# A change to a kernel

A Trainium2 kernel in raw Bass. Each change is traced through the code before it is run; then its result is given, and at the end why.

## The inputs

From the reference program:

~~~python
kernel_name = 'mk_flamingo_gated_d1_seqx_r4_2f8323'
~~~

The reference program's inputs, by name, type and shape:

~~~text
x: float32 [16, 128, 1024]
ctx_4096: float32 [16, 128, 1024]
g_xattn: float32 [1]
g_ffn: float32 [1]
L0_xattn_Wq: float32 [1024, 1024]
L0_xattn_bq: float32 [1024]
L0_xattn_Wk: float32 [1024, 1024]
L0_xattn_bk: float32 [1024]
L0_ffn_A_w: float32 [512, 1024]
L0_ffn_B_w: float32 [1024, 512]
L0_ffn_Wq_w: float32 [16, 1024]
L0_ffn_keys: float32 [64, 16]
~~~

## The kernel

This version passes the check below. Parts that the changes do not touch are left out, as marked.

~~~python
import concourse.bass as bass
from concourse import mybir
from contextlib import ExitStack
class SelfSync:
    def __init__(self, eng, sem):
        self.eng, self.sem, self.n = eng, sem, 0
    def restart(self):
        self.eng.sem_clear(self.sem)
        self.n = 0
    def done(self, ins):
        self.n += 1
        ins.then_inc(self.sem, 1)
        self.eng.wait_ge(self.sem, self.n)
def gated_xattn_moe(nc, x, x_t, ctx, ctx_t, smalls, ident_d, wq_d, wk_d, a_t, b_t, router_w, keys_t, out):
    f32, f32r, i32 = mybir.dt.float32, mybir.dt.float32r, mybir.dt.int32
    ALU, ACT, AX = mybir.AluOpType, mybir.ActivationFunctionType, mybir.AxisListType
    P = 128
    T, D = x.shape
    KD = D // P
    GT = 512
    NG = T // GT
    JB = GT // P
    NT = T // P
    H2 = D // 2
    NB = b_t.shape[0]
    KB = NB // P
    NE = keys_t.shape[1]
    RANK = NB // NE
    RD = keys_t.shape[0]
    ZC = NB // 2 + NE // 2
    SCALE = float(D) ** -0.5
    SCALING = 32 / 16
    EPS = 1e-5
    LOW = -3e38
    MAGIC = float(0x5F3759DF)
    x1_d = nc.dram_tensor("x1_scratch", (T, D), f32, kind="Internal").ap()
    ctx_mgr = ExitStack()
    with ctx_mgr:
        def sem(name):
            return ctx_mgr.enter_context(nc.semaphore(name))
        def persistent(name, shape, dt):
            return ctx_mgr.enter_context(nc.sbuf_tensor(name, shape, dt))
# ... lines 43 to 45 left out
            def tensor(self, name, shape, dt):
                return self.stack.enter_context(nc.sbuf_tensor(name, shape, dt))
# ... lines 48 to 50 left out
        ident = persistent("ident", [P, P], f32)
        ones = persistent("ones", [P, P], f32)
        small = persistent("small", [P, 2 * KD + 2], f32)
        bq_c, bk_c = small[:, 0:KD], small[:, KD:2 * KD]
        tanh_g = persistent("tanh_g", [P, 2], f32)
        neg_mean_w = persistent("neg_mean_w", [P, KD], f32)
        bn = persistent("bn", [P, 12], f32)
        mv = persistent("mv", [P, 2], f32)
        uk = persistent("uk", [P, KD + 1], f32)
# ... lines 60 to 71 stand in the diff
        gate_scale = persistent("gate_scale", [P, 4], f32)
        acc_u = persistent("acc_u", [P, D], f32)
        v_bc = persistent("v_bc", [P, D], f32)
        r_m = Region()
        mt = r_m.tensor("mt", [P, 2, KD, D], f32r)
        r_1 = Region()
        wq = r_1.tensor("wq", [P, 2, KD, D], f32r)
        r_2 = Region()
# ... lines 80 to 86 left out
        bt = r_3.tensor("bt", [P, 2, KB, D], f32r)
        bt_raw1 = r_3.tensor("bt_raw1", [P, KB // 2, D], f32)
        rw = r_3.tensor("rw", [RD, D], f32)
        kt = r_3.tensor("kt", [RD, NE], f32)
        r_3.again(), r_2.again()
        cn = r_2.tensor("cn", [P, 2, D], f32r)
        at = r_2.tensor("at", [P, 2, P], f32r)
        c_bc = r_2.tensor("c_bc", [P, GT], f32)
        logits = r_2.tensor("logits", [P, 2, P], f32)
        probs = r_2.tensor("probs", [P, 2, P], f32)
        r_2.again(), r_1.again()
        gbuf = r_1.tensor("gbuf", [P, KD, GT], f32)
        xt = r_1.tensor("xt", [P, KD, GT], f32)
# ... lines 100 to 117 stand in the diff
        wq_in = [sem(f"wq_in{i}") for i in range(2)]
        wk_in = [sem(f"wk_in{i}") for i in range(2)]
        ones_set, tanh_done = sem("ones_set"), sem("tanh_done")
        mean_done, wq_hi, wq_lo = sem("mean_done"), sem("wq_hi"), sem("wq_lo")
        wk_hi, wk_lo, wk_used = sem("wk_hi"), sem("wk_lo"), sem("wk_used")
        mt_done, mt_hi, mt_lo = sem("mt_done"), sem("mt_hi"), sem("mt_lo")
        uv_ready, uv_done, uk_set, v_set = sem("uv_ready"), sem("uv_done"), sem("uk_set"), sem("v_set")
        ct_in = [sem(f"ct_in{i}") for i in range(2)]
        ct_hi, ct_lo = sem("ct_hi"), sem("ct_lo")
        g_done, g_set = sem("g_done"), sem("g_set")
        xt_in = sem("xt_in")
        x_in = [sem(f"x_in{i}") for i in range(JB)]
        c_in = [sem(f"c_in{i}") for i in range(JB)]
        c_done, sc_done, cb_set = sem("c_done"), sem("sc_done"), sem("cb_set")
        max_done, exp_done = sem("max_done"), sem("exp_done")
        at_done, at_hi, at_lo = sem("at_done"), sem("at_hi"), sem("at_lo")
# ... lines 134 to 144 stand in the diff
        o_done, fin_set = sem("o_done"), sem("fin_set")
        out_st = [sem(f"out_st{i}") for i in range(4)]
        dve_self = sem("dve_self")
        block = ctx_mgr.enter_context(nc.Block())
        def f(ap):
            return ap.bitcast(f32)
        @block.sync
        def _(sp):
            sp.dma_start(small[:], smalls).then_inc(const_in, 16)
            def load_wk(n):
                if n >= 2:
                    sp.wait_ge(wk_lo, n - 1)
# ... lines 157 to 159 left out
            for k in range(KD):
                if k >= 2:
                    sp.wait_ge(wq_lo, k - 1)
# ... lines 163 to 174 left out
            sp.wait_ge(mt_done, 16)
            def load_xt(g):
                sp.dma_start(xt[:], x_t[:, bass.ds(g * GT, GT)].rearrange("(k p) t -> p k t", p=P))\
                    .then_inc(xt_in, 16)
            def load_c(g, j):
                sp.dma_start(c_nat[:, j, :], ctx[bass.ds(g * GT + j * P, P), :]).then_inc(c_in[j], 16)
            def load_x(g, j):
                sp.dma_start(x_nat[:, j, :], x[bass.ds(g * GT + j * P, P), :]).then_inc(x_in[j], 16)
            for j in range(JB):
                load_c(0, j)
            load_xt(0)
            for h in range(2):
                sp.wait_ge(ct_lo, 4 * (h + 1))
# ... lines 188 to 239 stand in the diff
                sp.wait_ge(out_st[u], 16 * (NT // 4))
# ... lines 241 to 246 stand in the diff
            nc.scalar.activation(tanh_g[:], small[:, 2 * KD:2 * KD + 2], ACT.Tanh).then_inc(tanh_done, 1)
            def split_wk(n):
                act.wait_ge(wk_in[n % 2], 16 * (n // 2 + 1))
                if n >= 2:
                    act.wait_ge(wk_used, n - 1)
                nc.scalar.activation(wk[:, n % 2, 0, :], wk_raw[:, n % 2, :], ACT.Copy).then_inc(wk_hi, 1)
            def evac_mt(p, b):
                act.wait_ge(mt_done, 8 * p + b + 1)
                nc.scalar.activation(mt[:, 0, 4 * p + b // 2, (b % 2) * H2:(b % 2 + 1) * H2], ps[:, b, :],
                                     ACT.Copy).then_inc(mt_hi, 1)
            for k in range(KD):
                split_wk(k)
                act.wait_ge(mean_done, k + 1)
                nc.scalar.activation(wq[:, 0, k, :], wq_raw[:, k % 2, :], ACT.Identity,
                                     bias=neg_mean_w[:, k:k + 1]).then_inc(wq_hi, 1)
# ... lines 262 to 266 left out
            def split_ct(g, k):
                act.wait_ge(ct_in[k // 4], g * 16 + 16)
                nc.scalar.activation(ct[:, 0, k, :], ct_raw[:, k, :], ACT.Copy).then_inc(ct_hi, 1)
# ... lines 270 to 274 left out
            for b in range(8):
                evac_mt(1, b)
            def evac_g(g, i):
                act.wait_ge(g_done, g * KD + (i + 1))
                nc.scalar.activation(gbuf[:, i, :], ps[:, i % 2, :], ACT.Identity, bias=uk[:, i:i + 1])\
                    .then_inc(g_set, 1)
            act.wait_ge(uv_done, 1)
            nc.scalar.activation(uk[:], ps[:, 2, 0:KD + 1], ACT.Copy).then_inc(uk_set, 1)
# ... lines 283 to 335 stand in the diff
                    nc.scalar.activation(xnt[:, 0, 4 * h:4 * h + 4, :].rearrange("p k t -> p (k t)"),
                                         ps[:, 2 + h, :], ACT.Copy).then_inc(xt_hi, 1)
            def split_zt(s):
                act.wait_ge(zt_done, s + 1)
                nc.scalar.activation(zgt[:, 0, :, :].rearrange("p k t -> p (k t)"), ps[:, 4, :], ACT.Copy)\
                    .then_inc(zt_hi, 1)
# ... lines 342 to 363 stand in the diff
        @block.vector
        def _(dve):
# ... lines 366 to 387 stand in the diff
                vh = v_bc[:, half * H2:(half + 1) * H2]
                raw = wk_raw[:, n % 2, :]
                if k == 0:
                    nc.vector.tensor_scalar(vh, raw, bq_c[:, 0:1], None, ALU.mult).then_inc(dve_self, 1)
                else:
                    nc.vector.scalar_tensor_tensor(vh, raw, bq_c[:, k:k + 1], vh, ALU.mult, ALU.add)\
                        .then_inc(dve_self, 1)
                own.n += 1
                dve.wait_ge(wk_hi, n + 1)
                tt(wk[:, n % 2, 1, :], raw, f(wk[:, n % 2, 0, :]), ALU.subtract).then_inc(wk_lo, 1)
                dve.wait_ge(dve_self, own.n)
            def evac_mt(p, b):
                dve.wait_ge(mt_hi, 8 * p + b + 1)
                cols = slice((b % 2) * H2, (b % 2 + 1) * H2)
# ... lines 402 to 404 left out
            for k in range(KD):
                raw = wq_raw[:, k % 2, :]
# ... lines 407 to 428 left out
            def split_ct(g, k):
                dve.wait_ge(ct_hi, g * KD + (k + 1))
                tt(ct[:, 1, k, :], ct_raw[:, k, :], f(ct[:, 0, k, :]), ALU.subtract).then_inc(ct_lo, 1)
# ... lines 432 to 438 left out
                evac_mt(1, b)
            dve.wait_ge(uv_done, 1)
            own.done(nc.vector.tensor_copy(v_bc[:].rearrange("p (h n) -> p h n", h=2), ps[:, 5:7, :]))
            def c_column(g, j):
                dve.wait_ge(c_in[j], g * 16 + 16)
                if not (isinstance(g, int) and g == 0 and j == 0):
                    dve.wait_ge(c_done, g * JB + j)
                nc.vector.scalar_tensor_tensor(acc_u[:], c_nat[:, j, :], 1.0, v_bc[:], ALU.mult, ALU.mult,
# ... lines 447 to 516 stand in the diff
                    tt(xnt[:, 1, 4 * h:4 * h + 4, :].rearrange("p k t -> p (k t)"), ps[:, 2 + h, :],
                       f(xnt[:, 0, 4 * h:4 * h + 4, :]).rearrange("p k t -> p (k t)"), ALU.subtract)\
                        .then_inc(xt_lo, 1)
            def split_zt(s):
                dve.wait_ge(zt_hi, s + 1)
                tt(zgt[:, 1, :, :].rearrange("p k t -> p (k t)"), ps[:, 4, :],
                   f(zgt[:, 0, :, :]).rearrange("p k t -> p (k t)"), ALU.subtract).then_inc(zt_lo, 1)
            def gates(s, u):
                dve.wait_ge(z_done, s + 1)
# ... lines 526 to 528 left out
                nc.vector.tensor_scalar(neg_top[:], top8[:, 0:1], -1.0, None, ALU.mult).then_inc(top_done, 1)
# ... lines 530 to 533 left out
                own.done(nc.vector.scalar_tensor_tensor(gate[:], sc[:, 2, :], LOW, sc[:, 3, :], ALU.is_equal,
                                                        ALU.mult, accum_out=gate_sum[:, 0:1]))
                nc.vector.tensor_tensor(
                    zg[:].rearrange("p (c e r) -> p c e r", c=2, r=RANK),
                    ps[:, 0:2, 0:NB // 2].rearrange("p c (e r) -> p c e r", r=RANK),
                    gate[:].rearrange("p (c e) -> p c e", c=2).unsqueeze(3).to_broadcast([P, 2, NE // 2, RANK]),
                    ALU.mult).then_inc(zg_set, 1)
                own.done(nc.vector.reciprocal(gate_sum[:, 1:2], gate_sum[:, 0:1]))
                own.done(nc.vector.scalar_tensor_tensor(gate_scale[:, u:u + 1], gate_sum[:, 1:2], SCALING,
# ... lines 543 to 572 stand in the diff
            split_zt(NT - 1)
            finish(NT - 1, 3)
        @block.tensor
        def _(pe):
            HILO = ((0, 0), (0, 1), (1, 0))
            for p in range(2):
                for k in range(KD):
# ... lines 580 to 583 left out
                    for j in range(4):
                        for h in range(2):
# ... lines 586 to 588 left out
                            for q, (a, c) in enumerate(HILO):
                                last = nc.tensor.matmul(ps[:, b, :], wk[:, n % 2, a, j * P:(j + 1) * P],
# ... lines 591 to 599 left out
            def g_chunk(g, i):
                if not isinstance(g, int) or g > 0:
                    pe.wait_ge(g_set, g * KD + (i - 1))
                elif i >= 2:
                    pe.wait_ge(g_set, i - 1)
                else:
                    pe.wait_ge(mt_lo, 8 + i + 1)
                for k in range(KD):
                    if i == 0:
                        pe.wait_ge(ct_lo, g * KD + (k + 1))
                        if isinstance(g, int) and g == 0 and k >= 4:
                            pe.wait_ge(mt_lo, 8 + 2 * (k - 4) + 1)
                    for q, (a, c) in enumerate(HILO):
                        last = nc.tensor.matmul(ps[:, i % 2, :], mt[:, a, k, i * P:(i + 1) * P], ct[:, c, k, :],
                                                start=(k == 0 and q == 0), stop=(k == KD - 1 and q == 2))
                last.then_inc(g_done, 1)
# ... lines 616 to 618 left out
            pe.wait_ge(mt_lo, 16)
            for i in range(KD):
                nc.tensor.matmul(ps[:, 2, i:i + 1], acc_u[:, i * P:(i + 1) * P], ones[:, 0:1], start=True, stop=True)
            nc.tensor.matmul(ps[:, 2, KD:KD + 1], ones[:], kb_part[:], start=True, stop=True)
            for h in range(2):
                last = nc.tensor.matmul(ps[:, 5 + h, :], ones[:], v_bc[:, h * H2:(h + 1) * H2], start=True, stop=True)
            last.then_inc(uv_done, 1)
# ... lines 626 to 667 stand in the diff
                pe.wait_ge(xn_set, s + 1)
                for h in range(2):
                    for k in range(4):
# ... lines 671 to 687 stand in the diff
                    last = nc.tensor.transpose(ps[:, 4, k * P:(k + 1) * P], zg[:, k * P:(k + 1) * P], ident[:])
                last.then_inc(zt_done, 1)
# ... lines 690 to 696 stand in the diff
                    for q, (a, c) in enumerate(HILO):
                        for h in range(2):
# ... lines 699 to 716 stand in the diff
            experts_out(NT - 1)
def kernel(x, ctx_4096, g_xattn, g_ffn, L0_xattn_Wq, L0_xattn_bq, L0_xattn_Wk, L0_xattn_bk,
           L0_ffn_A_w, L0_ffn_B_w, L0_ffn_Wq_w, L0_ffn_keys):
    import numpy as np
    import concourse.bacc as bacc
    from concourse.bass_utils import run_bass_kernel_spmd
    B, S, D = x.shape
# ... lines 724 to 742 left out
~~~

## The check

Each version is built for the chip and then run in the instruction-level simulator with its race detector on. The run must end, and the outputs must be finite and agree with the reference within bounds. A version can fail by a data race, a semaphore race, a deadlock, NaN or inf, wrong values, a read of memory that it has not written, or a refusal by the build. The simulator fills memory that was never written with NaN and refuses most reads of bytes that still belong to an earlier tile.

## Change 1, to the kernel above

~~~diff
--- before.py
+++ after.py
@@ -60,12 +60,14 @@
         kb_part = persistent("kb_part", [P, 1], f32)
         kb_junk = persistent("kb_junk", [P, KD], f32)
         c_cols = persistent("c_cols", [P, JB], f32)
-        rstd = persistent("rstd", [P, 4], f32)
+        rs = persistent("rs", [P, 4, JB], f32)
+        rstd = rs[:, 0, 0:1]
+        mv2 = persistent("mv2", [P, JB, 2], f32)
+        ln2 = persistent("ln2", [P, 2, NT], f32)
         row_max = persistent("row_max", [P, 1], f32)
         neg_max = persistent("neg_max", [P, 2], f32)
         row_sum = persistent("row_sum", [P, 2], f32)
         att_scale = persistent("att_scale", [P, 2], f32)
-        nmr = persistent("nmr", [P, 1], f32)
         top8 = persistent("top8", [P, 16], f32)
         neg_top = persistent("neg_top", [P, 1], f32)
         gate_sum = persistent("gate_sum", [P, 2], f32)
@@ -100,18 +102,20 @@
         x_nat = r_1.tensor("x_nat", [P, JB, D], f32)
         c_nat = r_1.tensor("c_nat", [P, JB, D], f32)
         r_1.again()
-        x1 = r_1.tensor("x1", [P, 4, D], f32)
+        x1_3 = r_1.tensor("x1_3", [P, D], f32)
+        bt_raw0 = r_1.tensor("bt_raw0", [P, KB // 2, D], f32)
+        r_1.tensor("pad_g", [P, KD * GT - 3 * D], f32)
         xn = r_1.tensor("xn", [P, D], f32)
         xnt = r_1.tensor("xnt", [P, 2, KD, P], f32r)
         zg = r_1.tensor("zg", [P, NB], f32)
         gate = r_1.tensor("gate", [P, NE], f32)
         sc = r_1.tensor("sc", [P, 4, NE], f32)
-        r_1.tensor("pad", [P, 2 * KD * GT + JB * D - 4 * D - D - 2 * KD * P - NB - 5 * NE], f32)
+        r_1.tensor("pad_x", [P, KD * GT + JB * D - D - 2 * KD * P - NB - 5 * NE], f32)
         zgt = r_1.tensor("zgt", [P, 2, KB, P], f32r)
         r_1.again(), r_m.again()
         art = r_m.tensor("art", [P, 2, KD, 2, ZC], f32r)
         at_raw = r_m.tensor("at_raw", [P, KD, NB], f32)
-        bt_raw0 = r_m.tensor("bt_raw0", [P, KB // 2, D], f32)
+        x1 = [r_m.tensor(f"x1_{i}", [P, D], f32) for i in range(3)] + [x1_3]
         r_m.again()
         ps = ctx_mgr.enter_context(nc.psum_tensor("ps", [P, 8, 512], f32))
         const_in, ident_in, rk_in = sem("const_in"), sem("ident_in"), sem("rk_in")
@@ -134,11 +138,11 @@
         cn_hi, cn_lo = sem("cn_hi"), sem("cn_lo")
         att_done, x1_done = sem("att_done"), sem("x1_done")
         x1_st = [sem(f"x1_st{i}") for i in range(JB)]
-        a_in = sem("a_in")
+        a_in = [sem(f"a_in{i}") for i in range(2)]
         b_in = [sem(f"b_in{i}") for i in range(2)]
-        r_done, ab_hi, ab_lo = sem("r_done"), sem("ab_hi"), sem("ab_lo")
+        r_done, ar_hi, ar_lo, b_hi, b_lo = (sem(n) for n in ("r_done", "ar_hi", "ar_lo", "b_hi", "b_lo"))
         x1_in = [sem(f"x1_in{i}") for i in range(4)]
-        ln_done, xn_set = sem("ln_done"), sem("xn_set")
+        ln2_set, xn_set = sem("ln2_set"), sem("xn_set")
         xt_done, xt_hi, xt_lo = sem("xt_done"), sem("xt_hi"), sem("xt_lo")
         z_done, top_done, e_done, zg_set = sem("z_done"), sem("top_done"), sem("e_done"), sem("zg_set")
         zt_done, zt_hi, zt_lo = sem("zt_done"), sem("zt_hi"), sem("zt_lo")
@@ -188,52 +192,64 @@
                 load_ct(1, h)
             for j in range(JB):
                 load_x(0, j)
-            def group(g, more_ct, more):
+            def group(g, more_ct):
                 if more_ct:
                     for h in range(2):
                         sp.wait_ge(ct_lo, g * KD + (KD + 4 * (h + 1)))
                         load_ct(g + 2, h)
-                if more:
-                    sp.wait_ge(sc_done, g * JB + JB)
-                    load_xt(g + 1)
+                sp.wait_ge(sc_done, g * JB + JB)
+                load_xt(g + 1)
                 for j in range(JB):
-                    if more:
-                        sp.wait_ge(cn_lo, g * JB + (j + 1))
-                        load_c(g + 1, j)
+                    sp.wait_ge(cn_lo, g * JB + (j + 1))
+                    load_c(g + 1, j)
                     sp.wait_ge(x1_done, g * JB + (j + 1))
                     sp.dma_start(x1_d[bass.ds(g * GT + j * P, P), :], x_nat[:, j, :]).then_inc(x1_st[j], 16)
-                    if more and j >= 1:
+                    if j >= 1:
                         sp.wait_ge(x1_st[j - 1], g * 16 + 16)
                         load_x(g + 1, j - 1)
-                if more:
-                    sp.wait_ge(x1_st[JB - 1], g * 16 + 16)
-                    load_x(g + 1, JB - 1)
+                sp.wait_ge(x1_st[JB - 1], g * 16 + 16)
+                load_x(g + 1, JB - 1)
             with sp.Fori(0, NG - 2) as g:
-                group(g, True, True)
-            group(NG - 2, False, True)
+                group(g, True)
+            group(NG - 2, False)
+            def load_x1(t, slot):
+                sp.dma_start(x1[slot][:], x1_d[bass.ds(t * P, P), :]).then_inc(x1_in[slot], 16)
             sp.wait_ge(g_done, NG * KD)
-            sp.dma_start(at_raw[:], a_t.rearrange("(k p) n -> p k n", p=P)).then_inc(a_in, 16)
+            load_x1(0, 0)
+            for h in range(2):
+                sp.dma_start(at_raw[:, 4 * h:4 * h + 4, :],
+                             a_t[h * H2:(h + 1) * H2, :].rearrange("(k p) n -> p k n", p=P)).then_inc(a_in[h], 16)
             sp.dma_start(rw[:], router_w).then_inc(rk_in, 16)
             sp.dma_start(kt[:], keys_t).then_inc(rk_in, 16)
+            load_x1(1, 1)
+            sp.wait_ge(sc_done, NT)
             for h, raw in enumerate((bt_raw0, bt_raw1)):
                 sp.dma_start(raw[:], b_t[h * (NB // 2):(h + 1) * (NB // 2), :].rearrange("(k p) n -> p k n", p=P))\
                     .then_inc(b_in[h], 16)
-            def load_x1(t, slot):
-                sp.dma_start(x1[:, slot, :], x1_d[bass.ds(t * P, P), :]).then_inc(x1_in[slot], 16)
-            sp.wait_ge(sc_done, NT)
-            for t in range(4):
-                load_x1(t, t)
-            group(NG - 1, False, False)
+            load_x1(2, 2)
+            load_x1(3, 3)
+            def store_out(t, u):
+                sp.wait_ge(fin_set, t + 1)
+                sp.dma_start(out[bass.ds(t * P, P), :], x1[u][:]).then_inc(out_st[u], 16)
+            def next_tile(t, u, n):
+                sp.wait_ge(out_st[u], n)
+                load_x1(t + 4, u)
+            for j in range(JB):
+                sp.wait_ge(x1_done, (NG - 1) * JB + j + 1)
+                sp.dma_start(x1_d[(NG - 1) * GT + j * P:(NG - 1) * GT + (j + 1) * P, :], x_nat[:, j, :])\
+                    .then_inc(x1_st[j], 16)
+                if j >= 1:
+                    store_out(j - 1, j - 1)
+                    next_tile(j - 1, j - 1, 16)
             for j in range(JB):
                 sp.wait_ge(x1_st[j], 16 * NG)
-            def store_out(t, u):
-                sp.wait_ge(fin_set, t + 1)
-                sp.dma_start(out[bass.ds(t * P, P), :], x1[:, u, :]).then_inc(out_st[u], 16)
-            with sp.Fori(0, NT // 4 - 1) as i:
+            with sp.Fori(0, 2) as i:
                 for w in range(4):
-                    store_out(i * 4 + w, w)
-                    sp.wait_ge(out_st[w], i * 16 + 16)
-                    load_x1(i * 4 + (w + 4), w)
+                    u = (w + 3) % 4
+                    store_out(i * 4 + (w + 3), u)
+                    next_tile(i * 4 + (w + 3), u, i * 16 + 16 * ((w + 3) // 4 + 1))
+            store_out(NT - 5, 3)
+            next_tile(NT - 5, 3, 16 * (NT // 4 - 1))
             for t in range(NT - 4, NT):
                 store_out(t, t % 4)
             for u in range(4):
@@ -241,6 +257,21 @@
         @block.gpsimd
         def _(pool):
             pool.memset(ones[:], 1.0).then_inc(ones_set, 1)
+            def split_c(g, j):
+                pool.wait_ge(cn_hi, g * JB + (j + 1))
+                nc.gpsimd.tensor_tensor(cn[:, 1, :], c_nat[:, j, :], f(cn[:, 0, :]), ALU.subtract)\
+                    .then_inc(cn_lo, 1)
+            with pool.Fori(0, NG - 1) as g:
+                for j in range(JB):
+                    split_c(g, j)
+            split_c(NG - 1, 0)
+            for k in range(KB):
+                raw = (bt_raw0, bt_raw1)[k // (KB // 2)]
+                pool.wait_ge(b_hi, k + 1)
+                nc.gpsimd.tensor_tensor(bt[:, 1, k, :], raw[:, k % (KB // 2), :], f(bt[:, 0, k, :]), ALU.subtract)\
+                    .then_inc(b_lo, 1)
+            for j in range(1, JB):
+                split_c(NG - 1, j)
         @block.scalar
         def _(act):
             act.wait_ge(const_in, 16)
@@ -283,53 +314,52 @@
             act.wait_ge(uk_set, 1)
             for i in range(KD):
                 evac_g(0, i)
-            def group(g, more):
-                if more:
-                    act.wait_ge(g_done, g * KD + KD)
-                    for k in range(KD):
-                        split_ct(g + 1, k)
+            def exp(g, j):
+                act.wait_ge(max_done, g * JB + (j + 1))
+                nc.scalar.activation(probs[:, j % 2, :], logits[:, j % 2, :], ACT.Exp,
+                                     bias=neg_max[:, j % 2:j % 2 + 1], scale=SCALE,
+                                     accum_out=row_sum[:, j % 2:j % 2 + 1]).then_inc(exp_done, 1)
+            def split_at(g, j):
+                act.wait_ge(at_done, g * JB + (j + 1))
+                nc.scalar.activation(at[:, 0, :], ps[:, 7, j * P:(j + 1) * P], ACT.Copy).then_inc(at_hi, 1)
+            def split_c(g, j):
+                act.wait_ge(c_in[j], g * 16 + 16)
+                if j > 0:
+                    act.wait_ge(att_done, g * JB + j)
+                nc.scalar.activation(cn[:, 0, :], c_nat[:, j, :], ACT.Copy).then_inc(cn_hi, 1)
+            def group_head(g):
                 act.wait_ge(sc_done, g * JB + JB)
                 nc.scalar.activation(c_bc[:], ps[:, 3, :], ACT.Identity, bias=uk[:, KD:KD + 1]).then_inc(cb_set, 1)
-                def exp(j):
-                    act.wait_ge(max_done, g * JB + (j + 1))
-                    nc.scalar.activation(probs[:, j % 2, :], logits[:, j % 2, :], ACT.Exp,
-                                         bias=neg_max[:, j % 2:j % 2 + 1], scale=SCALE,
-                                         accum_out=row_sum[:, j % 2:j % 2 + 1]).then_inc(exp_done, 1)
-                exp(0)
+                split_c(g, 0)
+                exp(g, 0)
+            with act.Fori(0, NG - 1) as g:
+                act.wait_ge(g_done, g * KD + KD)
+                for k in range(KD):
+                    split_ct(g + 1, k)
+                group_head(g)
                 for j in range(JB):
-                    if more:
-                        evac_g(g + 1, 2 * j)
-                    act.wait_ge(at_done, g * JB + (j + 1))
-                    nc.scalar.activation(at[:, 0, :], ps[:, 4, j * P:(j + 1) * P], ACT.Copy).then_inc(at_hi, 1)
-                    act.wait_ge(c_in[j], g * 16 + 16)
-                    nc.scalar.activation(cn[:, 0, :], c_nat[:, j, :], ACT.Copy).then_inc(cn_hi, 1)
+                    evac_g(g + 1, 2 * j)
+                    split_at(g, j)
                     if j + 1 < JB:
-                        exp(j + 1)
-                    if more:
-                        evac_g(g + 1, 2 * j + 1)
-            with act.Fori(0, NG - 1) as g:
-                group(g, True)
-            group(NG - 1, False)
-            act.wait_ge(a_in, 16)
-            for k in range(0, KD, 2):
+                        exp(g, j + 1)
+                    evac_g(g + 1, 2 * j + 1)
+                    if j + 1 < JB:
+                        split_c(g, j + 1)
+            def split_a(k):
+                act.wait_ge(a_in[k // 4], 16)
                 for kk in (k, k + 1):
                     last = nc.scalar.activation(art[:, 0, kk, :, 0:NB // 2],
                                                 at_raw[:, kk, :].rearrange("p (c n) -> p c n", c=2), ACT.Copy)
-                last.then_inc(ab_hi, 1)
-            act.wait_ge(r_done, 1)
-            nc.scalar.activation(art[:, 0, :, :, NB // 2:ZC],
-                                 ps[:, 7, :].rearrange("p (k c e) -> p k c e", k=KD, c=2), ACT.Copy)\
-                .then_inc(ab_hi, 1)
-            def split_b():
-                for h, raw in enumerate((bt_raw0, bt_raw1)):
-                    act.wait_ge(b_in[h], 16)
-                    for k in range(KB // 2):
-                        nc.scalar.activation(bt[:, 0, h * (KB // 2) + k, :], raw[:, k, :], ACT.Copy)\
-                            .then_inc(ab_hi, 1)
-            def normalize(s, u):
-                act.wait_ge(ln_done, s + 1)
-                nc.scalar.activation(xn[:], x1[:, u, :], ACT.Identity, bias=nmr[:], scale=rstd[:, 0:1])\
-                    .then_inc(xn_set, 1)
+                last.then_inc(ar_hi, 1)
+            def split_b(k):
+                h = k // (KB // 2)
+                act.wait_ge(b_in[h], 16)
+                nc.scalar.activation(bt[:, 0, k, :], (bt_raw0, bt_raw1)[h][:, k % (KB // 2), :], ACT.Copy)\
+                    .then_inc(b_hi, 1)
+            def normalize(t, u, n):
+                act.wait_ge(x1_in[u], n)
+                nc.scalar.activation(xn[:], x1[u][:], ACT.Identity, bias=ln2[:, 1, bass.ds(t, 1)],
+                                     scale=ln2[:, 0, bass.ds(t, 1)]).then_inc(xn_set, 1)
             def split_xt(s):
                 for h in range(2):
                     act.wait_ge(xt_done, s * 2 + (h + 1))
@@ -342,22 +372,46 @@
             def exp_top(s):
                 act.wait_ge(top_done, s + 1)
                 nc.scalar.activation(sc[:, 3, :], sc[:, 0, :], ACT.Exp, bias=neg_top[:]).then_inc(e_done, 1)
-            normalize(0, 0)
+            last_g = NG - 1
+            act.wait_ge(ln2_set, NG - 1)
+            group_head(last_g)
+            normalize(0, 0, 16)
+            split_a(0)
             split_xt(0)
-            split_b()
-            normalize(1, 1)
-            exp_top(0)
-            split_xt(1)
-            def tile(s, u):
-                split_zt(s - 1)
-                normalize(s + 1, (u + 1) % 4)
+            split_at(last_g, 0)
+            for k in range(2, KD, 2):
+                split_a(k)
+            act.wait_ge(r_done, 1)
+            nc.scalar.activation(art[:, 0, :, :, NB // 2:ZC],
+                                 ps[:, 1, :].rearrange("p (k c e) -> p k c e", k=KD, c=2), ACT.Copy)\
+                .then_inc(ar_hi, 1)
+            exp(last_g, 1)
+            for s in range(JB):
+                if s >= 1:
+                    split_zt(s - 1)
+                    split_at(last_g, s)
+                    if s + 1 < JB:
+                        exp(last_g, s + 1)
+                normalize(s + 1, (s + 1) % 4, 16 * ((s + 1) // 4 + 1))
+                if s == 0:
+                    for k in range(KB):
+                        split_b(k)
+                if s + 1 < JB:
+                    split_c(last_g, s + 1)
                 exp_top(s)
                 split_xt(s + 1)
-            with act.Fori(0, 3) as i:
+            def tile(s, u, n):
+                split_zt(s - 1)
+                normalize(s + 1, u, n)
+                exp_top(s)
+                split_xt(s + 1)
+            with act.Fori(0, 2) as i:
                 for w in range(4):
-                    tile(i * 4 + (w + 1), (w + 1) % 4)
-            for s in range(NT - 3, NT - 1):
-                tile(s, s % 4)
+                    if w == 3:
+                        act.wait_ge(ln2_set, i + 3)
+                    tile(i * 4 + (w + 4), (w + 1) % 4, i * 16 + 16 * ((w + 5) // 4 + 1))
+            for s in range(NT - 4, NT - 1):
+                tile(s, (s + 1) % 4, 16 * ((s + 1) // 4 + 1))
             split_zt(NT - 2)
             exp_top(NT - 1)
             split_zt(NT - 1)
@@ -366,22 +420,23 @@
             own = SelfSync(dve, dve_self)
             def tt(out_, a, b, op):
                 return nc.vector.tensor_tensor(out_, a, b, op)
-            def row_stats(src):
+            def row_stats(src, to=mv[:]):
                 nc.vector.bn_stats(bn[:, 0:6], src[:, 0:H2])
                 own.done(nc.vector.bn_stats(bn[:, 6:12], src[:, H2:D]))
-                return nc.vector.bn_aggr(mv[:], bn[:])
-            def rstd_of_var():
-                y, v, a, b = (rstd[:, c:c + 1] for c in range(4))
-                own.done(nc.vector.tensor_scalar(v, mv[:, 1:2], EPS, None, ALU.add))
+                return nc.vector.bn_aggr(to, bn[:])
+            def rstd_of(var, w):
+                y, v, h, a = (rs[:, c, 0:w] for c in range(4))
+                nc.vector.tensor_scalar(h, var, -0.5, -0.5 * EPS, ALU.mult, ALU.add)
+                own.done(nc.vector.tensor_scalar(v, var, EPS, None, ALU.add))
                 own.done(nc.vector.tensor_scalar(a.bitcast(i32), v.bitcast(i32), 1, None, ALU.logical_shift_right))
                 own.done(nc.vector.tensor_scalar(y.bitcast(i32), a.bitcast(i32), -1.0, MAGIC, ALU.mult, ALU.add))
-                for _ in range(3):
-                    own.done(nc.vector.scalar_tensor_tensor(a, y, v, y, ALU.mult, ALU.mult))
-                    own.done(nc.vector.tensor_scalar(b, a, -0.5, 1.5, ALU.mult, ALU.add))
-                    last = tt(y, y, b, ALU.mult)
-                    if _ < 2:
-                        own.done(last)
-                return last
+                for step in range(3):
+                    if w == 1:
+                        own.done(nc.vector.scalar_tensor_tensor(a, y, h, y, ALU.mult, ALU.mult))
+                    else:
+                        own.done(tt(a, y, y, ALU.mult))
+                        own.done(tt(a, a, h, ALU.mult))
+                    own.done(nc.vector.scalar_tensor_tensor(y, a, 1.5, y, ALU.add, ALU.mult))
             def split_wk(n):
                 half, k = divmod(n, KD)
                 dve.wait_ge(wk_in[n % 2], 16 * (n // 2 + 1))
@@ -447,70 +502,60 @@
                                                accum_out=c_cols[:, j:j + 1]).then_inc(c_done, 1)
             for j in range(JB):
                 c_column(0, j)
-            def group(g, more):
-                if more:
-                    for k in range(KD):
-                        split_ct(g + 1, k)
-                def softmax_head(j):
-                    dve.wait_ge(x_in[j], g * 16 + 16)
-                    own.done(row_stats(x_nat[:, j, :]))
-                    own.done(rstd_of_var())
-                    if j == 0:
-                        dve.wait_ge(cb_set, g + 1)
-                    if j >= 2:
-                        dve.wait_ge(exp_done, g * JB + (j - 1))
-                    own.done(nc.vector.scalar_tensor_tensor(
-                        logits[:, j % 2, :], ps[:, 2, j * P:(j + 1) * P], rstd[:, 0:1],
-                        c_bc[:, j * P:(j + 1) * P], ALU.mult, ALU.add))
-                    own.done(nc.vector.tensor_reduce(row_max[:], logits[:, j % 2, :], AX.X, ALU.max))
-                    nc.vector.tensor_scalar(neg_max[:, j % 2:j % 2 + 1], row_max[:], -SCALE, None, ALU.mult)\
-                        .then_inc(max_done, 1)
-                softmax_head(0)
-                for j in range(JB):
-                    dve.wait_ge(exp_done, g * JB + (j + 1))
-                    own.done(nc.vector.reciprocal(att_scale[:, 0:1], row_sum[:, j % 2:j % 2 + 1]))
-                    own.done(tt(att_scale[:, 1:2], att_scale[:, 0:1], tanh_g[:, 0:1], ALU.mult))
-                    dve.wait_ge(at_hi, g * JB + (j + 1))
-                    tt(at[:, 1, :], ps[:, 4, j * P:(j + 1) * P], f(at[:, 0, :]), ALU.subtract).then_inc(at_lo, 1)
-                    dve.wait_ge(cn_hi, g * JB + (j + 1))
-                    tt(cn[:, 1, :], c_nat[:, j, :], f(cn[:, 0, :]), ALU.subtract).then_inc(cn_lo, 1)
-                    if j + 1 < JB:
-                        softmax_head(j + 1)
-                    if more and j >= 1:
-                        c_column(g + 1, j - 1)
-                    dve.wait_ge(att_done, g * JB + (j + 1))
-                    nc.vector.scalar_tensor_tensor(
-                        x_nat[:, j, :].rearrange("p (h n) -> p h n", h=2), ps[:, 5:7, :], att_scale[:, 1:2],
-                        x_nat[:, j, :].rearrange("p (h n) -> p h n", h=2), ALU.mult, ALU.add).then_inc(x1_done, 1)
-                if more:
-                    c_column(g + 1, JB - 1)
+            def softmax_head(g, j):
+                dve.wait_ge(x_in[j], g * 16 + 16)
+                own.done(row_stats(x_nat[:, j, :]))
+                rstd_of(mv[:, 1:2], 1)
+                if j == 0:
+                    dve.wait_ge(cb_set, g + 1)
+                if j >= 2:
+                    dve.wait_ge(exp_done, g * JB + (j - 1))
+                own.done(nc.vector.scalar_tensor_tensor(
+                    logits[:, j % 2, :], ps[:, 7, j * P:(j + 1) * P], rstd,
+                    c_bc[:, j * P:(j + 1) * P], ALU.mult, ALU.add))
+                own.done(nc.vector.tensor_reduce(row_max[:], logits[:, j % 2, :], AX.X, ALU.max))
+                nc.vector.tensor_scalar(neg_max[:, j % 2:j % 2 + 1], row_max[:], -SCALE, None, ALU.mult)\
+                    .then_inc(max_done, 1)
+            def split_at(g, j):
+                dve.wait_ge(at_hi, g * JB + (j + 1))
+                tt(at[:, 1, :], ps[:, 7, j * P:(j + 1) * P], f(at[:, 0, :]), ALU.subtract).then_inc(at_lo, 1)
+                own.done(nc.vector.reciprocal(att_scale[:, 0:1], row_sum[:, j % 2:j % 2 + 1]))
+                own.done(tt(att_scale[:, 1:2], att_scale[:, 0:1], tanh_g[:, 0:1], ALU.mult))
+            def add_attended(g, j, bank):
+                dve.wait_ge(att_done, g * JB + (j + 1))
+                xj = x_nat[:, j, :].rearrange("p (h n) -> p h n", h=2)
+                nc.vector.scalar_tensor_tensor(xj, ps[:, bank:bank + 2, :], att_scale[:, 1:2], xj,
+                                               ALU.mult, ALU.add).then_inc(x1_done, 1)
+                dve.wait_ge(x1_done, g * JB + (j + 1))
+                own.done(row_stats(x_nat[:, j, :], mv2[:, j, :]))
+            def group_norms(g):
+                rstd_of(mv2[:, :, 1], JB)
+                nc.vector.tensor_copy(ln2[:, 0, bass.ds(g * JB, JB)], rs[:, 0, :])
+                nc.vector.scalar_tensor_tensor(ln2[:, 1, bass.ds(g * JB, JB)], mv2[:, :, 0], -1.0, rs[:, 0, :],
+                                               ALU.mult, ALU.mult).then_inc(ln2_set, 1)
+                dve.wait_ge(ln2_set, g + 1)
             dve.wait_ge(tanh_done, 1)
             with dve.Fori(0, NG - 1) as g:
                 own.restart()
-                group(g, True)
+                for k in range(KD):
+                    split_ct(g + 1, k)
+                softmax_head(g, 0)
+                for j in range(JB):
+                    split_at(g, j)
+                    if j + 1 < JB:
+                        softmax_head(g, j + 1)
+                    if j >= 1:
+                        c_column(g + 1, j - 1)
+                    add_attended(g, j, 5)
+                c_column(g + 1, JB - 1)
+                group_norms(g)
             own.restart()
-            group(NG - 1, False)
-            for k in range(0, KD, 2):
-                dve.wait_ge(ab_hi, k // 2 + 1)
+            def split_a(k):
+                dve.wait_ge(ar_hi, k // 2 + 1)
                 for kk in (k, k + 1):
                     last = tt(art[:, 1, kk, :, 0:NB // 2], at_raw[:, kk, :].rearrange("p (c n) -> p c n", c=2),
                               f(art[:, 0, kk, :, 0:NB // 2]), ALU.subtract)
-                last.then_inc(ab_lo, 1)
-            dve.wait_ge(ab_hi, 5)
-            tt(art[:, 1, :, :, NB // 2:ZC], ps[:, 7, :].rearrange("p (k c e) -> p k c e", k=KD, c=2),
-               f(art[:, 0, :, :, NB // 2:ZC]), ALU.subtract).then_inc(ab_lo, 1)
-            def split_b():
-                for h, raw in enumerate((bt_raw0, bt_raw1)):
-                    for k in range(KB // 2):
-                        dve.wait_ge(ab_hi, 6 + h * (KB // 2) + k)
-                        tt(bt[:, 1, h * (KB // 2) + k, :], raw[:, k, :], f(bt[:, 0, h * (KB // 2) + k, :]),
-                           ALU.subtract).then_inc(ab_lo, 1)
-            def layer_norm(s, u, n):
-                dve.wait_ge(x1_in[u], n)
-                own.done(row_stats(x1[:, u, :]))
-                own.done(rstd_of_var())
-                nc.vector.scalar_tensor_tensor(nmr[:], mv[:, 0:1], -1.0, rstd[:, 0:1], ALU.mult, ALU.mult)\
-                    .then_inc(ln_done, 1)
+                last.then_inc(ar_lo, 1)
             def split_xt(s):
                 for h in range(2):
                     dve.wait_ge(xt_hi, s * 2 + (h + 1))
@@ -543,30 +588,44 @@
                                                         tanh_g[:, 1:2], ALU.mult, ALU.mult))
             def finish(s, u):
                 dve.wait_ge(o_done, s + 1)
-                xu = x1[:, u, :].rearrange("p (h n) -> p h n", h=2)
+                xu = x1[u][:].rearrange("p (h n) -> p h n", h=2)
                 nc.vector.scalar_tensor_tensor(xu, ps[:, 5:7, :], gate_scale[:, u:u + 1], xu, ALU.mult, ALU.add)\
                     .then_inc(fin_set, 1)
-            layer_norm(0, 0, 16)
+            last_g = NG - 1
+            softmax_head(last_g, 0)
+            split_a(0)
             split_xt(0)
-            split_b()
-            dve.wait_ge(xn_set, 1)
-            layer_norm(1, 1, 16)
-            gates(0, 0)
-            split_xt(1)
-            def tile(s, u, n):
+            split_at(last_g, 0)
+            for k in range(2, KD, 2):
+                split_a(k)
+            dve.wait_ge(ar_hi, KD // 2 + 1)
+            tt(art[:, 1, :, :, NB // 2:ZC], ps[:, 1, :].rearrange("p (k c e) -> p k c e", k=KD, c=2),
+               f(art[:, 0, :, :, NB // 2:ZC]), ALU.subtract).then_inc(ar_lo, 1)
+            softmax_head(last_g, 1)
+            for s in range(JB):
+                if s >= 1:
+                    split_zt(s - 1)
+                    split_at(last_g, s)
+                    if s + 1 < JB:
+                        softmax_head(last_g, s + 1)
+                add_attended(last_g, s, 2)
+                gates(s, s % 4)
+                split_xt(s + 1)
+                if s >= 1:
+                    finish(s - 1, (s - 1) % 4)
+            group_norms(last_g)
+            def tile(s, u):
                 split_zt(s - 1)
-                dve.wait_ge(xn_set, s + 1)
-                layer_norm(s + 1, (u + 1) % 4, n)
                 gates(s, u)
                 split_xt(s + 1)
                 finish(s - 1, (u - 1) % 4)
-            with dve.Fori(0, 3) as i:
+            with dve.Fori(0, 2) as i:
                 own.restart()
                 for w in range(4):
-                    tile(i * 4 + (w + 1), (w + 1) % 4, i * 16 + 16 * ((w + 2) // 4 + 1))
+                    tile(i * 4 + (w + 4), w)
             own.restart()
-            for s in range(NT - 3, NT - 1):
-                tile(s, s % 4, 16 * ((s + 1) // 4 + 1))
+            for s in range(NT - 4, NT - 1):
+                tile(s, s % 4)
             split_zt(NT - 2)
             gates(NT - 1, 3)
             finish(NT - 2, 2)
@@ -626,42 +685,43 @@
             for i in range(1, KD):
                 g_chunk(0, i)
             pe.wait_ge(ident_in, 16)
-            def group(g, more):
+            def scores(g):
                 pe.wait_ge(xt_in, g * 16 + 16)
                 pe.wait_ge(g_set, g * KD + KD)
                 for j in range(JB):
                     cols = slice(j * P, (j + 1) * P)
                     for k in range(KD):
-                        nc.tensor.matmul(ps[:, 2, cols], xt[:, k, cols], gbuf[:, k, cols],
+                        nc.tensor.matmul(ps[:, 7, cols], xt[:, k, cols], gbuf[:, k, cols],
                                          start=(k == 0), stop=(k == KD - 1))
                     pe.wait_ge(c_done, g * JB + (j + 1))
                     nc.tensor.matmul(ps[:, 3, cols], c_cols[:, j:j + 1].to_broadcast([P, P]), ident[:],
                                      start=True, stop=True).then_inc(sc_done, 1)
-                if more:
-                    g_chunk(g + 1, 0)
+            def transpose_probs(g, j):
+                pe.wait_ge(exp_done, g * JB + (j + 1))
+                nc.tensor.transpose(ps[:, 7, j * P:(j + 1) * P], probs[:, j % 2, :], ident[:]).then_inc(at_done, 1)
+            def attend(g, j, bank):
+                pe.wait_ge(at_lo, g * JB + (j + 1))
+                pe.wait_ge(cn_lo, g * JB + (j + 1))
+                for h in range(2):
+                    for q, (a, c) in enumerate(HILO):
+                        last = nc.tensor.matmul(ps[:, bank + h, :], at[:, a, :], cn[:, c, h * H2:(h + 1) * H2],
+                                                start=(q == 0), stop=(q == 2))
+                last.then_inc(att_done, 1)
+            with pe.Fori(0, NG - 1) as g:
+                scores(g)
+                g_chunk(g + 1, 0)
                 for j in range(JB):
-                    pe.wait_ge(exp_done, g * JB + (j + 1))
-                    nc.tensor.transpose(ps[:, 4, j * P:(j + 1) * P], probs[:, j % 2, :], ident[:])\
-                        .then_inc(at_done, 1)
-                    if more:
-                        g_chunk(g + 1, 2 * j + 1)
+                    transpose_probs(g, j)
+                    g_chunk(g + 1, 2 * j + 1)
                     if j > 0:
                         pe.wait_ge(x1_done, g * JB + j)
-                    pe.wait_ge(at_lo, g * JB + (j + 1))
-                    pe.wait_ge(cn_lo, g * JB + (j + 1))
-                    for h in range(2):
-                        for q, (a, c) in enumerate(HILO):
-                            last = nc.tensor.matmul(ps[:, 5 + h, :], at[:, a, :], cn[:, c, h * H2:(h + 1) * H2],
-                                                    start=(q == 0), stop=(q == 2))
-                    last.then_inc(att_done, 1)
-                    if more and j + 1 < JB:
+                    attend(g, j, 5)
+                    if j + 1 < JB:
                         g_chunk(g + 1, 2 * j + 2)
-            with pe.Fori(0, NG - 1) as g:
-                group(g, True)
-            group(NG - 1, False)
+            scores(NG - 1)
             pe.wait_ge(rk_in, 32)
             for k in range(KD):
-                last = nc.tensor.matmul(ps[:, 7, k * NE:(k + 1) * NE], rw[:, k * P:(k + 1) * P], kt[:],
+                last = nc.tensor.matmul(ps[:, 1, k * NE:(k + 1) * NE], rw[:, k * P:(k + 1) * P], kt[:],
                                         start=True, stop=True)
             last.then_inc(r_done, 1)
             def transpose_x(s):
@@ -671,17 +731,18 @@
                         c = 4 * h + k
                         last = nc.tensor.transpose(ps[:, 2 + h, k * P:(k + 1) * P], xn[:, c * P:(c + 1) * P], ident[:])
                     last.then_inc(xt_done, 1)
-            def experts_in(s, first=False):
-                for k in range(KD):
+            def experts_in(s, ks=range(KD), first=False):
+                for k in ks:
                     if k % 4 == 0:
                         pe.wait_ge(xt_lo, s * 2 + (k // 4 + 1))
                     if first and k == 0:
-                        pe.wait_ge(ab_lo, 5)
+                        pe.wait_ge(ar_lo, KD // 2 + 1)
                     for q, (a, c) in enumerate(HILO):
                         for h in range(2):
                             last = nc.tensor.matmul(ps[:, h, 0:ZC], xnt[:, a, k, :], art[:, c, k, h, :],
                                                     start=(k == 0 and q == 0), stop=(k == KD - 1 and q == 2))
-                last.then_inc(z_done, 1)
+                if ks[-1] == KD - 1:
+                    last.then_inc(z_done, 1)
             def transpose_z(s):
                 pe.wait_ge(zg_set, s + 1)
                 for k in range(KB):
@@ -690,7 +751,7 @@
             def experts_out(s, first=False):
                 pe.wait_ge(zt_lo, s + 1)
                 if first:
-                    pe.wait_ge(ab_lo, 5 + KB)
+                    pe.wait_ge(b_lo, KB)
                 else:
                     pe.wait_ge(fin_set, s)
                 for k in range(KB):
@@ -699,18 +760,26 @@
                             last = nc.tensor.matmul(ps[:, 5 + h, :], zgt[:, a, k, :], bt[:, c, k, h * H2:(h + 1) * H2],
                                                     start=(k == 0 and q == 0), stop=(k == KB - 1 and q == 2))
                 last.then_inc(o_done, 1)
+            last_g = NG - 1
             transpose_x(0)
-            experts_in(0, True)
-            transpose_x(1)
-            transpose_z(0)
-            def tile(s, first=False):
+            transpose_probs(last_g, 0)
+            for s in range(JB):
+                experts_in(s, range(KD // 2), first=(s == 0))
+                pe.wait_ge(xt_lo, s * 2 + 2)
+                attend(last_g, s, 2)
+                experts_in(s, range(KD // 2, KD))
+                pe.wait_ge(x1_done, last_g * JB + s + 1)
+                transpose_x(s + 1)
+                if s >= 1:
+                    experts_out(s - 1, first=(s == 1))
+                if s + 1 < JB:
+                    transpose_probs(last_g, s + 1)
+                transpose_z(s)
+            with pe.Fori(JB, NT - 1) as s:
                 experts_in(s)
                 transpose_x(s + 1)
-                experts_out(s - 1, first)
+                experts_out(s - 1)
                 transpose_z(s)
-            tile(1, True)
-            with pe.Fori(2, NT - 1) as s:
-                tile(s)
             experts_in(NT - 1)
             experts_out(NT - 2)
             transpose_z(NT - 1)
~~~

### Trace

1. Hunks, in order.
 - Buffers: `rs`, `mv2`, `ln2` replace `rstd`, `nmr`. `x1` becomes three tensors in `r_m` plus `x1_3` in `r_1`; `bt_raw0` moves to `r_1`.
 - Semaphores: `a_in` is split in two, `ab_*` becomes `ar_*`/`b_*`, `ln2_set` replaces `ln_done`.
 - Sync queue: last group unrolled and mixed with `load_x1`, `store_out`, `next_tile`.
 - Gpsimd: takes the lo halves of `cn` and `bt`.
 - Scalar: `split_c` moves, `normalize` reads `ln2`, last group interleaved with tiles 0 to 3.
 - Vector: new `rstd_of`, `add_attended`, `group_norms`; row statistics taken from `x_nat` after the addition.
 - Tensor: scores and transposes share bank 7, router product in bank 1, last attend in banks 2 and 3.

2. Sizes. `"p (k c e) -> p k c e", k=KD` over 512 columns and `zgt` over bank 4 fit KD=8, NE=64, KB=4, NB=512, ZC=288. Old tiles 1..12 plus `range(NT - 3, NT - 1)` give NT=16, NG=4.

3. Do the overlays fit? In words, `r_m` holds 9216+4096+3*1024=16384, equal to `mt` (2*8*1024). In `r_1`, 1024+2048+1024=4096 covers `gbuf`; `xn` to `sc` is 3904, plus pad 4288, is 8192, so `zgt` starts on `c_nat[:, 0]`. Live ranges: `at_raw` and `x1[0]` follow `g_done` 32; `bt_raw0` and `x1_3` follow `sc_done` 16, after the last `gbuf` read. `xn` lies on `xt`, and scalar passes `sc_done` 16 in `group_head` first. `zgt` follows `zt_done` 1, and the tensor queue waited for `cn_lo` 13 before that. No overlap is left open.

4. Do scores and transposes collide in bank 7? Softmax reads for j=0 follow `cb_set`, which follows all four `sc_done`. Transpose j waits for `exp_done` j+1. Vector does `split_at(g, j)` (wait `at_hi`, hence `at_done`) before `softmax_head(g, j + 1)`. The next transpose follows that head through `max_done` and `exp_done`. `scores(g + 1)` follows `attend(g,3)`, which waited for `at_lo`. The accesses alternate, so the bank × quadrant collision that the Trainium skill describes under PSUM does not arise here.

5. Banks 0 to 6 in the last group. Bank 1 holds the router product until `ar_lo` 5, which `experts_in(0)` awaits. Banks 2 and 3: `transpose_x(0)` follows the scalar read of bank 3; attend waits for `xt_lo` 2s+2; the next transpose waits for `x1_done` 13+s. The attended sums in banks 5 and 6 are last read by `x1_done` 12; after that `experts_out` writes there, and from its second call on it waits for `fin_set`. Bank 4 is guarded by `zt_lo`. All close.

6. Can the last group deadlock? Scalar: head, `normalize(0)`, `split_a(0)`, `split_xt(0)`, `split_at(3,0)`, remaining `split_a`, router, `exp(3,1)`. Vector mirrors that order. Gpsimd does `split_c(3,0)`, four `b_lo`, then `split_c(3,1)`; scalar emits `split_b` before `split_c(3,1)`, and `b_in` needs only `sc_done` 16. `next_tile(0, 0, 16)` needs `fin_set` 1, reached at vector s=1 with slots 1 and 2 already loaded; `normalize(4)` comes only at s=3. No cycle is seen.

7. Counts. `ln2_set`: the w=3 trip of i=0 needs group 2 for tile 8 and waits for 3; i=1 needs group 3 for tile 12 and waits for 4. `out_st`: w=0 is t=3 with 16, w=1 is t=4 with 32, t=11 with 48. They agree.

8. Arithmetic and operands. `h` = -0.5(var+EPS), `a` = h*y*y, y becomes (a+1.5)*y, which is Newton's step. `mv2[:, :, 1]` and `rs[:, c, 0:4]` both have four columns. Gpsimd operands are all SBUF. `ln2[:, 1, bass.ds(t, 1)]` puts a register offset on a scalar pointer; whether the builder takes it is not shown in the printed lines.

9. `cn` reuse. `split_c(g, j)` waits for `att_done` g*4+j at j>0; at j=0 `sc_done` g*4+4 follows attend(g-1,3), because matmuls complete in program order by the TensorE page of the Trainium skill. The gpsimd read is covered by `cn_lo`.

10. Who reads `x_nat` last? Old statistics ran in the softmax head, before `x1_done`. Now `add_attended` writes `xj` with `.then_inc(x1_done, 1)`, waits for it itself, and only then runs `own.done(row_stats(x_nat[:, j, :], mv2[:, j, :]))`. Does the sync queue know of those reads before it reloads `x_nat`?
 - g=0, j=0: store after `x1_done` 1; `load_x(1, 0)` is issued in the j=1 pass, after `x1_done` 2. That increment belongs to the next addition, after the awaited statistics of j=0. Ordered. Likewise j=1 behind `x1_done` 3 and j=2 behind 4.
 - g=0, j=3: the store waits for `x1_done` 4. Then `sp.wait_ge(x1_st[JB - 1], g * 16 + 16)` and `load_x(g + 1, JB - 1)`. `x1_st[3]` counts only the store DMA. `x1_done` 4 fires before the two `bn_stats` on `x_nat[:, 3, :]`.

11. Could another wait close j=3? After those statistics vector signals `c_done` through `c_column(g + 1, 3)` and `ln2_set`. The sync queue waits on neither before the load, and its `cn_lo` and `sc_done` waits lie earlier in the pass. `dve_self` is vector's own. So the DMA write of `x_nat[:, 3, :]` and the vector read of it are unordered at g=0, 1 and 2. The store's round trip (about 2 µs fixed, by the DMA page of the Trainium skill) would usually outlast the reads, so values may come out right; duration is not an order. At g=3 no reload follows.

12. Weighing. Space, banks, counts and queue order hold. The register-offset pointer is a lesser doubt about the build. The unordered reload of `x_nat[:, 3, :]` stands on every schedule and is first met at g=0. The forecast is a data race report, with a pass possible only if the detector judges by simulated times.

Verdict before the run: it fails with a data race (chance of passing: 20 in 100).

### Result

The version failed with a data race.

~~~text
RaceCondition: Single-core race (core 0)
WRITE(x_nat) without proper synchronization with prior op READ(x_nat) which is DVE instruction #217, but this WRITE is only synchronized with DVE instructions through #216. The current op is SDMA packets on HWDGE queue of SP (qSPDynamicHW) engines 0,1,2,3,4,5,6,7,8,9,10,11,12,13,14,15 (#53 on engine 0).
Prior Instruction I-1453 : DVE BNStats wait:S[x1_done]>=R[DVE_tmp_1437] out=[dt.float32@bn_set:[[12, 128], [1, 6]]] in=[dt.float32@x_nat_set+3072:[[4096, 128], [1, 512]]] 
Current Instruction I-230 :  SP DMACopy wait:S[x1_st3]>=R[SP_tmp_187] out=[dt.float32@x_nat_set+3072:[[4096, 128], [1, 1024]], R64[SP_bcreg0_lo:SP_bcreg0_hi]] in=[dt.float32@in_x_set:R[SP_tmp_216][[1024, 128], [1, 1024]], R64[SP_bcreg0_lo:SP_bcreg0_hi]] queue=qSPDynamicHW mode=Copy oob_is_err=True cce_op=AluOpType.bypass single_packet=False ant_dge_precooked=True  update:S[x_in3]+=16
~~~

## Trying a fix

Step 10 found this fault, and step 11 left it open. READ #217, with offset 3072, is the first `bn_stats` on `x_nat[:, 3, :]`; `x1_done` covers only through #216, the addition. The WRITE is `load_x(g + 1, JB - 1)`, whose `x1_st3` wait counts only the store. The repair needs a count signalled after the statistics: `ln2_set`.

~~~diff
--- before.py
+++ after.py
@@ -209,4 +209,5 @@
                         load_x(g + 1, j - 1)
                 sp.wait_ge(x1_st[JB - 1], g * 16 + 16)
+                sp.wait_ge(ln2_set, g + 1)
                 load_x(g + 1, JB - 1)
             with sp.Fori(0, NG - 2) as g:
~~~

`group_norms(g)` raises `ln2_set` to g+1 after the awaited statistics of all four blocks, so the reload follows both `bn_stats` reads. No cycle arises: vector's preceding `c_column(g + 1, 3)` needs only `load_c(g + 1, 3)`, issued earlier in the same pass. Later increments follow the counted ones on the vector queue. The remaining risk is a second fault in the long last group, hidden so far because the first race stopped the run. Chance of passing: 75 in 100.

The patched version passed the check.

The run confirms that no race is reported once the reload of `x_nat[:, 3, :]` waits for `ln2_set`; the patched version was not run on a chip. The patch cures the fault with more order than needed: the load now also waits for `c_column(g + 1, JB - 1)` and the arithmetic of `group_norms(g)`, neither of which reads `x_nat`. Calling the latter before the former would drop the wait for `c_column`; that order was not run. The forecast's "needs only" omits `dve.wait_ge(c_done, g * JB + j)`, Vector's own earlier count.

## Why change 1 failed

The deciding rule comes from the code and the message: a semaphore increment signalled before a read gives, by itself, no order between that read and a later overwrite. Before the change the printed statistics on `x_nat` ran in `softmax_head`, ahead of the addition, so `x1_done` covered them; those of the sum were taken in `layer_norm` from the reloaded `x1`. On a chip nothing orders the pair either; damage is possible but not shown; not run.

The trace in hindsight. The forecast of a data race was right. Steps 10 and 11 decided it, and they hold. Step 8 left the register-offset pointer in `ln2` open; the build accepted it, and the patched version keeps it and passes in the simulator.

To carry over. When a change adds a read of a buffer after the semaphore increment that releases it for reuse, check that every later overwrite is ordered after that read, for example by a wait on the increment of the read itself or of a later compute instruction of the same engine. Look above all at the last block of a loop: here the earlier blocks were covered by the next addition's `x1_done`, and the last had no such increment before its reload.
